# Two modulated transformer layers with softmax and linear attention and expert routing

A Trainium2 kernel in raw Bass, and a series of changes to it. Each change is traced through the code, then its result is given.

The kernel fills five instruction queues, `PE`, `VE`, `SC`, `GP` and `SP`, and `Queue.play` replays each on its engine with the waits that `need` kept and one semaphore increment per item. Layer 0 runs causal softmax attention over 128 units (8 batches times 16 heads), then routes tokens to 8 experts with top-2; layer 1 runs linear attention, then 16 experts with top-4. Activations stay in `X`, while scores, projections and expert products pass through eight PSUM banks whose last reader is kept in `free`. An op is ordered by the tickets given to it, each a semaphore and a count; a DMA group adds 16 per transfer, so its last ticket stands for all its transfers. A wait that a queue has already made is not emitted again, because `seen` remembers the highest value per semaphore.

## The inputs

The reference program's inputs, by name, type and shape:

~~~text
L0_attn_x: float32 [8, 256, 256]
L0_attn_Wq: float32 [256, 2048]
L0_attn_Wk: float32 [256, 512]
L0_attn_Wv: float32 [256, 512]
L0_attn_Wo: float32 [2048, 256]
L0_attn_gq: float32 [128]
L0_attn_gk: float32 [128]
L0_ffn_gate_w: float32 [8, 256]
L0_ffn_w1: float32 [8, 176, 256]
L0_ffn_w2: float32 [8, 256, 176]
L0_ffn_w3: float32 [8, 176, 256]
L0_ffn_sw1: float32 [176, 256]
L0_ffn_sw2: float32 [256, 176]
L0_ffn_sw3: float32 [176, 256]
L0_ffn_expert_bias: float32 [8]
L0_c: float32 [8, 256]
L0_wmod: float32 [256, 1536]
L1_attn_w_q: float32 [128, 256]
L1_attn_w_k: float32 [128, 256]
L1_attn_w_v: float32 [128, 256]
L1_attn_w_o: float32 [256, 128]
L1_attn_gate: float32 [1]
L1_attn_M: float32 [128, 128]
L1_attn_z: float32 [128]
L1_ffn_norm_w: float32 [256]
L1_ffn_gate_w: float32 [16, 256]
L1_ffn_gate_b: float32 [16]
L1_ffn_w1: float32 [16, 512, 256]
L1_ffn_b1: float32 [16, 512]
L1_ffn_w2: float32 [16, 256, 256]
L1_ffn_b2: float32 [16, 256]
L1_c: float32 [8, 256]
L1_wmod: float32 [256, 1536]
~~~

## The kernel

This version passes the check below. Parts that the changes do not touch are left out, as marked.

~~~python
import numpy as np
import concourse.bass as bass
from concourse import mybir
from contextlib import ExitStack
ALU = mybir.AluOpType
ACT = mybir.ActivationFunctionType
AXX = mybir.AxisListType.X
F32 = mybir.dt.float32
BF16 = mybir.dt.bfloat16
U32 = mybir.dt.uint32
I32 = mybir.dt.int32
NB, NT = 8, 16
REG = 2048 + 128
MOE = {0: dict(E=8, K=2, NBLK=39), 1: dict(E=16, K=4, NBLK=79)}
class Queue:
    def __init__(self, sem):
        self.items, self.sem, self.count, self.seen = [], sem, 0, {}
    def op(self, fn, *waits):
        self.count += 1
        self.items.append((self.need(waits), fn, (self.sem, 1)))
        return (self.sem, self.count)
    def dma(self, fn, group, *waits):
        group[1] += 16
        self.items.append((self.need(waits), fn, (group[0], 16)))
        return (group[0], group[1])
    def need(self, waits):
        out = []
        for w in waits:
            if w is None:
                continue
            sem, val = w
            if self.seen.get(id(sem), 0) < val:
                self.seen[id(sem)] = val
                out.append((sem, val))
        return out
    def play(self, eng):
        for needs, fn, (sem, n) in self.items:
            for s, v in needs:
                eng.wait_ge(s, v)
            fn(eng).then_inc(sem, n)
def build(nc, I, out):
    ctx = ExitStack()
    with ctx:
        def sb(name, shape, dt=F32):
            return ctx.enter_context(nc.sbuf_tensor(name, shape, dt))
        def sem(name):
            return ctx.enter_context(nc.semaphore(name))
        def group(name):
            return [sem(name), 0]
        PE, VE, SC, GP, SP = (Queue(sem(n)) for n in ("q_pe", "q_dve", "q_act", "q_pool", "q_sp"))
        bank = [ctx.enter_context(nc.psum_tensor(f"bank{i}", [128, 512], F32)) for i in range(8)]
        free = [None] * 8
        modD = [nc.dram_tensor(f"modD{l}", (8, 1536), F32, kind="Internal").ap() for l in range(2)]
        xsD = [nc.dram_tensor(f"xsD{l}", (128 + MOE[l]["E"] * REG, 256), BF16 if l == 0 else F32, kind="Internal").ap() for l in range(2)]
        ysD = [nc.dram_tensor(f"ysD{l}", (MOE[l]["NBLK"] * 128, 256), BF16 if l == 0 else F32, kind="Internal").ap() for l in range(2)]
        RA = sb("RA", [128, 16384])
        RB = sb("RB", [128, 8192])
        X = sb("X", [128, NT, 256])
        BC = sb("BC", [128, 8, 1024])
        RC = sb("RC", [128, 6144])
        U = sb("U", [128, 4992])
# ... lines 62 to 67 left out
        def ra(a, n):
            return RA[:, a:a + n]
# ... lines 70 to 78 left out
        P = RB[:, 0:1152].rearrange("p (r n) -> p r n", r=3)
        PT = RB[:, 1152:1920].rearrange("p (r n) -> p r n", r=2)
        OT = RB[:, 1920:2432].rearrange("p (r n) -> p r n", r=2)
# ... lines 82 to 84 left out
        wmod = [BC[:, :, :].rearrange("p b n -> p (b n)")[:, 3072 * l:3072 * l + 3072].rearrange("p (c n) -> p c n", c=2) for l in range(2)]
        ident = sb("ident", [128, 128])
        cb16 = sb("cb16", [128, 128 * 4], BF16)
        identb, triadd, ustrict, ones_b = (cb16[:, 128 * i:128 * i + 128] for i in range(4))
        mask1 = sb("mask1", [128, 384], BF16)
        onesf = sb("onesf", [128, 1])
        half = sb("half", [128, 16])
        iotaE = sb("iotaE", [128, 16])
        baseE = [sb(f"baseE{l}", [128, 16]) for l in range(2)]
        ecol = sb("ecol", [16, 4])
# ... lines 95 to 106 left out
        gat = sb("gat", [128, 4])
        g_c = group("d_const")
        g_w = group("d_wattn")
        g_m = group("d_wmod")
        g_x = group("d_x")
        g_l1 = group("d_l1small")
        g_sw = group("d_sw")
        g_bf = group("d_bf")
        def load(q, g, dst, src):
            return q.dma(lambda e: e.dma_start(dst, src), g)
        def rowbc(ap, n):
            return ap.rearrange("(a n) -> a n", a=1).partition_broadcast(n) if False else ap
        for l in range(2):
            t_wm = load(SP, g_m, wmod[l], I[f"L{l}_wmod"].rearrange("(c p) n -> p c n", c=2))
        cT = sb("cT", [128, 2, 2, 8])
        for l in range(2):
            t_wm = load(SP, g_m, cT[:, l, :, :], I[f"cT{l}"].rearrange("(c p) n -> p c n", c=2))
        for dst, name in ((ident[:, :], "ident"), (iotaE[:, :], "iotaE"),
                          (baseE[0][:, :], "base0"), (baseE[1][:, :], "base1"), (ecol[:, :], "ecol"),
                          (iotaB[:, :], "iotaB"), (rowB[0:1, :], "rowB")):
            load(SC, g_c, dst, I[name])
        for i, n in enumerate(("L0_attn_gq", "L0_attn_gk")):
            load(SC, g_c, gqk[:, i:i + 1], I[n].rearrange("(p a) -> p a", a=1))
        t_c = load(SC, g_c, ebias[:, :], I["L0_ffn_expert_bias"].rearrange("(a n) -> a n", a=1).broadcast_to([128, 8]))
        g_cb = group("d_cb16")
        load(GP, g_cb, cb16[:, :], I["cb16"])
        t_cb = load(GP, g_cb, mask1[:, :], I["mask1"])
        x_v = I["L0_attn_x"].rearrange("b (t p) d -> p (b t) d", p=128)
        t_x = []
        g_xs = [group(f"d_x{i}") for i in range(4)]
        for i in range(4):
            t_x += [load(SC, g_xs[i], X[:, 4 * i:4 * i + 4, :], x_v[:, 4 * i:4 * i + 4, :])] * 4
        load(SP, g_w, Wk, I["L0_attn_Wk"].rearrange("(c p) n -> p c n", c=2))
        load(SP, g_w, Wv, I["L0_attn_Wv"].rearrange("(c p) n -> p c n", c=2))
        load(SP, g_w, Wq, I["L0_attn_Wq"].rearrange("(c p) n -> p c n", c=2))
        t_w = load(SP, g_w, Wo, I["L0_attn_Wo"].rearrange("(h p) n -> p h n", p=128))
        load(SP, g_sw, sw13[:, :, :], I["sw13"].rearrange("(c p) n -> p c n", c=2))
        load(SP, g_sw, sw2[:, :, :], I["sw2"].rearrange("(c p) n -> p c n", c=2))
        t_sw = load(SP, g_sw, gw0[:, :, :], I["gw0"].rearrange("(c p) n -> p c n", c=2))
        load(GP, g_bf, w13[:, :, :, :].rearrange("p c e n -> p c (e n)"), I["w13"].rearrange("(c p) n -> p c n", c=2))
        t_bf = load(GP, g_bf, w2[:, :, :, :].rearrange("p c e n -> p c (e n)"), I["w2"].rearrange("(c p) n -> p c n", c=2))
        load(SP, g_l1, gw1[:, :, :], I["gw1"].rearrange("(c p) n -> p c n", c=2))
        load(SP, g_l1, gb1[:, :], I["L1_ffn_gate_b"].rearrange("(a n) -> a n", a=1).broadcast_to([128, 16]))
        load(SP, g_l1, nw[:, :], I["nw"])
        load(SP, g_l1, Mz[:, 0:128], I["L1_attn_M"])
        load(SP, g_l1, Mz[:, 128:129], I["L1_attn_z"].rearrange("(p a) -> p a", a=1))
        t_l1 = load(SP, g_l1, gat[:, 0:1], I["L1_attn_gate"].rearrange("(a n) -> a n", a=1).broadcast_to([128, 1]))
        t_k = VE.op(lambda e: e.memset(onesf[:, :], 1.0))
        t_k = VE.op(lambda e: e.memset(half[:, :], -0.5))
        t_gk = VE.op(lambda e: e.tensor_tensor(gqk[:, 2:3], gqk[:, 0:1], gqk[:, 1:2], ALU.mult), t_c)
        bhD = nc.dram_tensor("bhD", (3, 16, 768), BF16, kind="Internal").ap()
        bb = RA[0:16, 10240:11008]
        bh = RA[0:16, 11008:12160].bitcast(BF16).rearrange("p (s n) -> p s n", s=3)
        g_bb, g_bh, g_b3 = group("d_bb"), group("d_bh"), group("d_b3")
        SP.dma(lambda e: e.dma_start(bb[:, 0:512], I["b1"]), g_bb)
        t = SP.dma(lambda e: e.dma_start(bb[:, 512:768], I["L1_ffn_b2"]), g_bb)
        for s in range(3):
            t = VE.op(lambda e, s=s: e.tensor_copy(bh[:, s, :], bb), t)
# ... lines 165 to 176 left out
        t_sT = VE.op(lambda e: e.tensor_tensor(sT[:, :, :, :], th[:, :, :, :], cT[:, :, :, :], ALU.mult), t)
        g_bc = [group(f"d_bc{b}") for b in range(8)]
        g_md = group("d_modD")
        t_modT, t_md = [], []
        for l in range(2):
            for j in range(4):
                def f(e, l=l, j=j):
                    for c in range(2):
                        m = e.matmul(bank[l][:, 8 * j:8 * j + 8], wmod[l][:, c, 128 * j:128 * j + 128], sT[:, l, c, :], start=(c == 0), stop=(c == 1))
                    return m
# ... lines 187 to 192 left out
                def f(e, l=l, n=n, k=k):
                    for c in range(2):
                        m = e.matmul(bank[k][0:8, :], sT[:, l, c, :], wmod[l][:, c, 512 * n:512 * n + 512], start=(c == 0), stop=(c == 1))
                    return m
# ... lines 197 to 211 left out
        def load_bc(l, b, *waits):
            return SP.dma(lambda e: e.dma_start(BC[:, b, :], modD[l][b:b + 1, 512:1536].broadcast_to([128, 1024])), g_bc[b], *waits)
# ... lines 214 to 219 left out
        xn_free = [None, None]
        def rsqrt(dst, src, n, *waits):
            return GP.op(lambda e: e.tensor_tensor(dst, src, half[:, 0:n], ALU.pow), t_k, *waits)
        def layernorm(j):
            t = VE.op(lambda e: e.bn_stats(st6[:, j, :], X[:, j, :]), t_X[j])
            t = VE.op(lambda e: e.bn_aggr(mv[:, j, :], st6[:, j, :]), t)
            t = VE.op(lambda e: e.tensor_scalar(rs[:, j, 0:1], mv[:, j, 1:2], 1e-5, None, ALU.add), t)
            t = rsqrt(rs[:, j, 1:2], rs[:, j, 0:1], 1, t)
            return VE.op(lambda e: e.tensor_scalar(xn[:, j % 2, :], X[:, j, :], mv[:, j, 0:1], rs[:, j, 1:2], ALU.subtract, ALU.mult),
                         t, xn_free[j % 2])
        def transposed_h(l, b, bk, dst, dst_free):
            tx = [layernorm(2 * b), layernorm(2 * b + 1)]
            def f(e):
                for t in range(2):
                    for c in range(2):
                        m = e.transpose(bank[bk][:, c * 256 + t * 128:c * 256 + t * 128 + 128], xn[:, t, c * 128:c * 128 + 128], ident[:, :])
                return m
            tp = PE.op(f, *tx, free[bk], t_c)
            xn_free[0] = xn_free[1] = tp
            for c in range(2):
                t = SC.op(lambda e, c=c: e.activation(dst[:, c, :], bank[bk][:, c * 256:c * 256 + 256], ACT.Identity,
                                                      bias=modT[:, l, c, b:b + 1], scale=modT[:, l, 2 + c, b:b + 1]),
                          tp, t_modT[l], dst_free)
            free[bk] = t
            return t
        RT = [{}, {}]
        for l in range(2):
            E, K = MOE[l]["E"], MOE[l]["K"]
# ... lines 248 to 251 left out
            RT[l]["Macc"] = sb(f"Macc{l}", [128, NT + 1, E], BF16)
            RT[l]["g_s"] = [group(f"d_sc{l}_{i}") for i in range(4)]
            RT[l]["t_M"] = VE.op(lambda e, l=l: e.memset(RT[l]["Macc"][:, 0, :], 0.0))
        hh = sb("hh", [128, 2, 256])
        FB = U[:, 2752:4992]
        hhT = FB[:, 0:512].rearrange("p (r c n) -> p r c n", r=2, c=2)
        act = FB[:, 512:1216].rearrange("p (r n) -> p r n", r=2)
        xsc = FB[:, 1216:2240].rearrange("p (r n) -> p r n", r=2)
        YG = FB[:, 0:2048].rearrange("p (r k n) -> p r k n", r=2, k=4)
# ... lines 261 to 264 left out
        xsc_free = [[None], [None]]
        st = {}
        def ffn_a(l, j, bk):
            r = j % 2
            b = j // 2
            t = layernorm(j)
            t1 = GP.op(lambda e: e.tensor_tensor(hh[:, r, :], xn[:, r, :], BC[:, b, 512:768], ALU.mult), t, t_bc[b], *hh_free[r])
            xn_free[r] = t1
            t = GP.op(lambda e: e.tensor_tensor(hh[:, r, :], hh[:, r, :], BC[:, b, 256:512], ALU.add), t1)
            src = hh[:, r, :]
            if l == 1:
                s2 = rt[:, r, 0:1]
                t2 = SC.op(lambda e: e.activation(act[:, r, 0:256], hh[:, r, :], ACT.Square, accum_out=s2), t)
                t2 = VE.op(lambda e: e.tensor_scalar(rt[:, r, 1:2], s2, 1.0 / 256, 1e-5, ALU.mult, ALU.add), t2)
                t2 = rsqrt(rt[:, r, 2:3], rt[:, r, 1:2], 1, t2)
                src = xsc[:, r, 0:256]
                tn = VE.op(lambda e: e.tensor_scalar(src, hh[:, r, :], rt[:, r, 2:3], None, ALU.mult), t2, *xsc_free[r])
                ta = GP.op(lambda e: e.tensor_tensor(hh[:, r, :], hh[:, r, :], BC[:, b, 768:1024], ALU.mult), tn)
                t_X[j] = GP.op(lambda e: e.tensor_tensor(X[:, j, :], X[:, j, :], hh[:, r, :], ALU.add), ta)
                hh_free[r] = [t_X[j]]
                t = tn
            st[l, j, "h"] = t
            def f(e):
                for c in range(2):
                    m = e.transpose(bank[bk][:, c * 128:c * 128 + 128], src[:, c * 128:c * 128 + 128], ident[:, :])
                return m
            tp = PE.op(f, t, free[bk])
# ... lines 292 to 299 left out
        def ffn_b(l, j, bk):
            r = j % 2
            E, K = MOE[l]["E"], MOE[l]["K"]
            R = RT[l]
            gw = gw0 if l == 0 else gw1
            ps = bank[bk]
            def f(e):
                for c in range(2):
                    m = e.matmul(ps[:, 0:E], hhT[:, r, c, :], gw[:, c, :], start=(c == 0), stop=(c == 1))
                return m
# ... lines 310 to 326 left out
            if l == 1:
                tn = VE.op(lambda e: e.tensor_scalar(w[:, 3:4], v8[:, 0:1], -1.0, None, ALU.mult), t)
                te = SC.op(lambda e: e.activation(w[:, 40:44], v8[:, 0:4], ACT.Exp, bias=w[:, 3:4], accum_out=w[:, 4:5]), tn)
                te = VE.op(lambda e: e.reciprocal(w[:, 5:6], w[:, 4:5]), te)
                R["t_G"] = VE.op(lambda e: e.tensor_scalar(R["G"][:, j, :], w[:, 40:44], w[:, 5:6], None, ALU.mult), te)
            t = VE.op(lambda e: e.max_index(ri[:, r, :], v8, lg), t)
            t = VE.op(lambda e: e.tensor_copy(ixf, ri[:, r, :]), t)
            t = VE.op(lambda e: e.tensor_tensor(oh, iotaE[:, 0:E].unsqueeze(1).broadcast_to([128, K, E]),
                                                ixf[:, 0:K].unsqueeze(2).broadcast_to([128, K, E]), ALU.is_equal), t)
            t_oh = t
            t = VE.op(lambda e: e.tensor_reduce(pr, oh.rearrange("p k e -> p e k"), AXX, ALU.add), t)
            t2 = VE.op(lambda e: e.tensor_tensor(R["Macc"][:, j + 1, :], R["Macc"][:, j, :], pr, ALU.add), t, R["t_M"])
            def f(e):
                e.matmul(ps[:, 64:64 + E], ones_b, R["Macc"][:, j, :], start=True, stop=False)
                e.matmul(ps[:, 64:64 + E], ustrict, R["Mj"][:, r, :], start=False, stop=True)
                return e.matmul(ps[:, 128:129], ones_b, R["Macc"][:, j, 0:1], start=True, stop=True)
# ... lines 343 to 376 left out
            def f(e):
                for c in range(2):
                    m = e.matmul(ps[:, 0:352], hhT[:, r, c, :], sw13[:, c, :], start=(c == 0), stop=(c == 1))
                return m
# ... lines 381 to 386 left out
            def f(e):
                for c in range(2):
                    m = e.transpose(ps[0:88, c * 128:c * 128 + 128], act[:, r, c * 88:c * 88 + 88], ident[:, :])
                return m
            tp = PE.op(f, t)
            t = SC.op(lambda e: e.activation(actT[:, r, :, :], ps[0:88, 0:256].rearrange("p (c n) -> p c n", c=2), ACT.Copy, scale=0.5), tp)
            def f(e):
                for c in range(2):
                    m = e.matmul(ps[:, 256:512], actT[:, r, c, :], sw2[:, c, :], start=(c == 0), stop=(c == 1))
                return m
# ... lines 397 to 405 left out
        SCK = 128.0
        def att_h(b):
            old = qst.get(8 * b - 9, {}).get("mm")
            t_hT[b] = transposed_h(0, b, 6, hT[:, b % 2, :, :], old)
        def att_kv(b, t):
            r = b % 2
            ps = bank[6]
            def f(e):
                for c in range(2):
                    m = e.matmul(ps[:, :], hT[:, r, c, t * 128:t * 128 + 128], Wk[:, c, :], start=(c == 0), stop=(c == 1))
                return m
            tp = PE.op(f, t_hT[b], t_w, free[6])
            for g in range(4):
                ta = SC.op(lambda e, g=g: e.activation(junk[:, 0:128], ps[:, g * 128:g * 128 + 128], ACT.Square, accum_out=ss[:, t, g:g + 1]),
                           tp, (SC.sem, SC.count))
            tv = VE.op(lambda e: e.tensor_scalar(ss[:, t, 4:8], ss[:, t, 0:4], 1.0 / 128, 1e-6, ALU.mult, ALU.add), ta)
            tg = rsqrt(kr[:, t, 0:4], ss[:, t, 4:8], 4, tv)
            tk = VE.op(lambda e: e.tensor_tensor(kn[:, t, :].rearrange("p (g n) -> p g n", g=4), ps[:, :].rearrange("p (g n) -> p g n", g=4),
                                                 kr[:, t, 0:4].unsqueeze(2).broadcast_to([128, 4, 128]), ALU.mult), tg, kvs.get((b - 1, t, "tr")))
            def f(e):
                for g in range(4):
                    m = e.transpose(ps[:, g * 128:g * 128 + 128], kn[:, t, g * 128:g * 128 + 128], ident[:, :])
                return m
            tp = PE.op(f, tk)
            kvs[b, t, "tr"] = tp
            old = un.get((16 * (b - 1) - 1, "S"))
            kvs[b, t, "k"] = VE.op(lambda e: e.tensor_scalar(kT[:, r, :, t * 128:t * 128 + 128], ps[:, :].rearrange("p (g n) -> p g n", g=4),
                                                             gqk[:, 2:3], None, ALU.mult), tp, t_gk, old, t_bh)
            def f(e):
                for c in range(2):
                    m = e.matmul(ps[:, :], hT[:, r, c, t * 128:t * 128 + 128], Wv[:, c, :], start=(c == 0), stop=(c == 1))
                return m
            tp = PE.op(f, kvs[b, t, "k"])
            old = un.get((16 * (b - 1) - 1, "PV"))
            free[6] = kvs[b, t, "v"] = SC.op(lambda e: e.activation(Vt[:, r, t, :], ps[:, :], ACT.Copy), tp, old)
        junk = RB[:, 3968:4096]
        def att_q(p):
            b, h = p // 8, 2 * (p % 8)
            d = qst[p] = {}
            def f(e):
                for i in range(2):
                    for c in range(2):
                        m = e.matmul(bank[0][:, i * 256:i * 256 + 256], Wq[:, c, (h + i) * 128:(h + i) * 128 + 128], hT[:, b % 2, c, :],
                                     start=(c == 0), stop=(c == 1))
                return m
            d["mm"] = PE.op(f, t_hT[b], t_w, free[0])
            free[0] = d["q"] = VE.op(lambda e: e.tensor_copy(qT[:, p % 2, :, :].rearrange("p h n -> p (h n)"), bank[0][:, :]), d["mm"],
                                     un.get((2 * p - 3, "S")))
            d["sq"] = GP.op(lambda e: e.tensor_tensor(sq, qT[:, p % 2, :, :].rearrange("p h n -> p (h n)"),
                                                      qT[:, p % 2, :, :].rearrange("p h n -> p (h n)"), ALU.mult), d["q"],
                            qst.get(p - 1, {}).get("ss"))
        def att_ss(p):
            d = qst[p]
            def f(e):
                for n in range(4):
                    m = e.matmul(bank[7][:, n:n + 1], sq[:, n * 128:n * 128 + 128], onesf[:, :], start=True, stop=True)
                return m
            d["ss"] = PE.op(f, d["sq"], t_k, free[7])
            free[7] = t = VE.op(lambda e: e.tensor_scalar(qs[:, p % 2, 0:4], bank[7][:, 0:4], 128e-6, None, ALU.add), d["ss"])
            d["r"] = rsqrt(qs[:, p % 2, 4:8], qs[:, p % 2, 0:4], 4, t, un.get((2 * p - 3, "e")))
        def att_s(u):
            b, h = u // 16, u % 16
            p, i, r, g = u // 2, u % 2, b % 2, h // 4
            ps = bank[1 + u % 2]
            def f(e):
                q, k = qT[:, p % 2, i, :], kT[:, r, g, :]
                e.matmul(ps[:, 0:128], q[:, 0:128], k[:, 0:128], start=True, stop=False)
                e.matmul(ps[:, 0:128], identb, triadd, start=False, stop=True)
                e.matmul(ps[:, 128:384], q[:, 128:256], k[:, 0:256], start=True, stop=False)
                return e.matmul(ps[:, 256:384], identb, triadd, start=False, stop=True)
            un[u, "S"] = PE.op(f, t_cb, qst[p]["q"], kvs[b, 0, "k"], kvs[b, 1, "k"], free[1 + u % 2])
        def att_e(u):
            ps = bank[1 + u % 2]
            p, i, m = u // 2, u % 2, u % 3
            s = sm[:, m, :]
            rq = qs[:, p % 2, 4 + 2 * i:6 + 2 * i]
            t = VE.op(lambda e: e.tensor_reduce(s[:, 0:1], ps[:, 0:128], AXX, ALU.max), un[u, "S"])
            t = VE.op(lambda e: e.tensor_reduce(s[:, 1:2], ps[:, 128:384], AXX, ALU.max), un[u, "S"])
            t = VE.op(lambda e: e.scalar_tensor_tensor(s[:, 2:4], s[:, 0:2], -1.0, rq, ALU.mult, ALU.mult), t, qst[p]["r"])
            SC.op(lambda e: e.activation(P[:, m, 0:128], ps[:, 0:128], ACT.Exp, bias=s[:, 2:3], scale=rq[:, 0:1], accum_out=s[:, 4:5]),
                  t, un.get((u - 3, "T")))
            t = SC.op(lambda e: e.activation(P[:, m, 128:384], ps[:, 128:384], ACT.Exp, bias=s[:, 3:4], scale=rq[:, 1:2], accum_out=s[:, 5:6]))
            free[1 + u % 2] = un[u, "e"] = t
            t = VE.op(lambda e: e.reciprocal(s[:, 6:8], s[:, 4:6]), t)
            VE.op(lambda e: e.tensor_scalar(P[:, m, 0:128], P[:, m, 0:128], s[:, 6:7], None, ALU.mult), t)
            un[u, "P"] = VE.op(lambda e: e.tensor_scalar(P[:, m, 128:384], P[:, m, 128:384], s[:, 7:8], None, ALU.mult))
        def att_t(u):
            m = u % 3
            def f(e):
                for n in range(3):
                    k = e.transpose(bank[3][:, n * 128:n * 128 + 128], P[:, m, n * 128:n * 128 + 128], ident[:, :])
                return k
            un[u, "T"] = PE.op(f, un[u, "P"], free[3])
            free[3] = un[u, "PT"] = SC.op(lambda e: e.activation(PT[:, u % 2, :], bank[3][:, 0:384], ACT.Copy), un[u, "T"], un.get((u - 2, "PV")))
        def att_pv(u):
            b, h = u // 16, u % 16
            r, g = b % 2, h // 4
            def f(e):
                v = Vt[:, r, :, g * 128:g * 128 + 128]
                e.matmul(bank[4][:, 0:256], v[:, 0, :], PT[:, u % 2, 0:256], start=True, stop=False, skip_group_check=True)
                return e.matmul(bank[4][:, 128:256], v[:, 1, :], PT[:, u % 2, 256:384], start=False, stop=True, skip_group_check=True)
            un[u, "PV"] = PE.op(f, un[u, "PT"], free[4], kvs[b, 0, "v"], kvs[b, 1, "v"])
            free[4] = un[u, "O"] = VE.op(lambda e: e.tensor_copy(OT[:, u % 2, :], bank[4][:, 0:256]), un[u, "PV"], un.get((u - 2, "W")))
        def att_w(u):
            b, h = u // 16, u % 16
            def f(e):
                for t in range(2):
                    m = e.matmul(bank[5][:, t * 256:t * 256 + 256], OT[:, u % 2, t * 128:t * 128 + 128], Wo[:, h, :],
                                 start=(h == 0 and t == 0), stop=(h == 15), skip_group_check=True)
                return m
            un[u, "W"] = PE.op(f, un[u, "O"], free[5])
        def att_res(l, b, bk, tp):
            for t in range(2):
                j = 2 * b + t
                tt = VE.op(lambda e, t=t: e.tensor_tensor(xn[:, t, :], bank[bk][:, t * 256:t * 256 + 256], BC[:, b, 0:256], ALU.mult),
                           tp, t_bc[b], xn_free[t])
                free[bk] = tt
                t_X[j] = VE.op(lambda e, t=t, j=j: e.tensor_tensor(X[:, j, :], X[:, j, :], xn[:, t, :], ALU.add), tt)
                xn_free[t] = t_X[j]
# ... lines 525 to 527 left out
        NU = 128
        for u in range(-4, NU + 17):
# ... lines 530 to 538 left out
            if 0 <= u - 1 < NU:
                att_w(u - 1)
                if (u - 1) % 16 == 15:
                    att_res(0, (u - 1) // 16, 5, un[u - 1, "W"])
            if 0 <= u < NU:
                att_pv(u)
# ... lines 545 to 562 left out
        def spread(l):
            E, K, NBLK = (MOE[l][k] for k in ("E", "K", "NBLK"))
            R = RT[l]
            w = WK[:, 2304:2704]
            wb = sb(f"spb{l}", [16, 160], BF16)
            wi = sb(f"spi{l}", [16, 8], I32)
            ps = bank[0]
            Mt = R["Macc"][:, NT, :]
            def f(e):
                e.matmul(ps[0:E, 0:1], Mt, ones_b[:, 0:1], start=True, stop=True)
                return e.matmul(ps[0:1, 16:16 + E], ones_b[:, 0:1], Mt, start=True, stop=True)
            tp = PE.op(f, R["t_M"], free[0])
            zi = sb(f"zi{l}", [1, 16], I32)
            t0 = VE.op(lambda e: e.tensor_tensor(zi[0:1, 0:E], ps[0:1, 16:16 + E], baseE[l][0:1, 0:E], ALU.add), tp)
            t = VE.op(lambda e: e.tensor_scalar(wi[0:E, 0:1], ps[0:E, 0:1], 127.0, None, ALU.add), tp)
            t = VE.op(lambda e: e.tensor_scalar(wi[0:E, 1:2], wi[0:E, 0:1], 7, None, ALU.logical_shift_right), t)
            t = VE.op(lambda e: e.tensor_copy(w[0:E, 0:1], wi[0:E, 1:2]), t)
            t = VE.op(lambda e: e.tensor_scalar(wb[0:E, 0:128], ones_b[0:E, :], w[0:E, 0:1], None, ALU.mult), t, t_cb)
            def f(e):
                e.matmul(ps[0:E, 40:41], ustrict[0:E, 0:E], wb[0:E, 0:1], start=True, stop=True)
                return e.matmul(ps[:, 64:64 + E], wb[0:E, 0:128], ustrict[0:E, 0:E], start=True, stop=True)
            tp = PE.op(f, t, t0)
            VE.op(lambda e: e.tensor_copy(w[0:E, 1:2], ps[0:E, 40:41]), tp)
            t = VE.op(lambda e: e.tensor_tensor(w[0:E, 2:3], ps[0:E, 40:41], w[0:E, 0:1], ALU.add), tp)
            tb = VE.op(lambda e: e.scalar_tensor_tensor(w[:, 16:16 + E], ps[:, 64:64 + E], -128.0, baseE[l][:, 0:E], ALU.mult, ALU.add), tp)
            free[0] = tb
            t = VE.op(lambda e: e.scalar_tensor_tensor(w[0:E, 3:4], w[0:E, 1:2], -128.0, ecol[0:E, 1 + l:2 + l], ALU.mult, ALU.add), t)
            VE.op(lambda e: e.tensor_scalar(w[0:E, 80:160], iotaB[0:E, :], w[0:E, 1:2], None, ALU.is_ge), t)
            t = VE.op(lambda e: e.tensor_scalar(w[0:E, 160:240], iotaB[0:E, :], w[0:E, 2:3], None, ALU.is_ge))
            t = VE.op(lambda e: e.tensor_tensor(w[0:E, 240:320], w[0:E, 80:160], w[0:E, 160:240], ALU.subtract), t)
            def f(e):
                e.matmul(ps[0:1, 0:80], w[0:E, 3:4], w[0:E, 240:320], start=True, stop=True)
                e.matmul(ps[0:1, 80:160], onesf[0:E, :], w[0:E, 240:320], start=True, stop=True)
                return e.matmul(ps[0:1, 160:240], ecol[0:E, 0:1], w[0:E, 240:320], start=True, stop=True)
# ... lines 597 to 610 left out
            R["yu"] = yu
            g_z = group(f"d_z{l}")
            zx = U[:, 4096:4352]
            t_z = GP.op(lambda e: e.memset(zx, 0.0), *R["t_s"].values())
            z = zx if l == 1 else zx[:, 0:128].bitcast(BF16)
            SP.dma(lambda e: e.dma_start(xsD[l][0:128, :], z), g_z, t_z)
            for ex in range(E):
                def f(e, ex=ex):
                    r = e.value_load(zi[0:1, ex:ex + 1], min_val=128, max_val=128 + E * REG - 128)
                    return e.dma_start(xsD[l][bass.ds(r, 128), :], z)
                tz = SP.dma(f, g_z, t0)
            return bi, t_bi, tz, t_yu
        def BCw(l, n):
            return scr[:, 0:n].rearrange("p (n e) -> p n e", e=MOE[l]["E"])
        WK = U
        scr = WK[:, 1280:2304]
        XB = WK[:, 0:768].rearrange("p (r n) -> p r n", r=3)
        XT = WK[:, 768:1280].rearrange("p (r c n) -> p r c n", r=2, c=2)
        AA, AB, AC = (WK[:, 1280 + 512 * i:1792 + 512 * i].rearrange("p (r n) -> p r n", r=2) for i in range(3))
        AT = WK[:, 2816:3328].rearrange("p (r c n) -> p r c n", r=2, c=2)
        YB = WK[:, 3328:4096].rearrange("p (r n) -> p r n", r=3)
        fr = {}
        def experts(l, bi, t_bi, t_rows, t_wts, bias=None):
            E, K, NBLK = (MOE[l][k] for k in ("E", "K", "NBLK"))
            dt = BF16 if l == 0 else F32
            H = 176 if l == 0 else 256
            HC = H // 2
            gl = [group(f"d_xb{l}_{i}") for i in range(3)]
            gs = [group(f"d_yb{l}_{i}") for i in range(3)]
            idt = identb if l == 0 else ident[:, :]
            d = {}
            def view(t, r, n):
                return t[:, r, 0:n] if l == 1 else t[:, r, 0:(n + 1) // 2].bitcast(BF16)
            def ld(n):
                def f(e):
                    r = e.value_load(bi[0:1, 1, n:n + 1], min_val=0, max_val=E * REG)
                    return e.dma_start(view(XB, n % 3, 256), xsD[l][bass.ds(r, 128), :])
                d[n, "ld"] = SP.dma(f, gl[n % 3], t_bi, *t_rows, d.get((n - 3, "xt")))
            def s1(n):
                ps = bank[0 + n % 2] if l == 1 else bank[0 + n % 2][:, :].bitcast(BF16)
                bk = n % 2
                def f(e):
                    for c in range(2):
                        m = e.transpose(ps[:, c * 128:c * 128 + 128], view(XB, n % 3, 256)[:, c * 128:c * 128 + 128], idt)
                    return m
# ... lines 656 to 663 left out
                free[bk] = d[n, "xT"] = t
            def s2(n):
                bk = 2 + n % 2
                ps = bank[bk]
# ... lines 668 to 670 left out
                def f(e):
                    r = e.value_load(bi[0:1, 0, n:n + 1], min_val=0, max_val=E - 1)
                    if l == 1:
                        e.matmul(ps[:, :], ones_b[0:3, :], B1[0:3, bass.ds(r, 1), :].rearrange("p a n -> p (a n)"), start=True, stop=False)
                    for c in range(2):
                        w = w13[:, c, bass.ds(r, 1), :] if l == 0 else W1[:, bass.ds(r, 1), c, :]
                        m = e.matmul(ps[:, 0:2 * H], xt[:, c * 128:c * 128 + 128], w.rearrange("p a n -> p (a n)"),
                                     start=(c == 0 and l == 0), stop=(c == 1))
                    return m
# ... lines 680 to 699 left out
                def f(e):
                    for c in range(2):
                        m = e.transpose(ps[0:HC, c * 128:c * 128 + 128], ac[:, c * HC:c * HC + HC], idt)
                    return m
# ... lines 704 to 715 left out
                def f(e):
                    r = e.value_load(bi[0:1, 0, n:n + 1], min_val=0, max_val=E - 1)
                    if l == 1:
                        e.matmul(ps[:, 0:256], ones_b[0:3, :], B2[0:3, bass.ds(r, 1), :].rearrange("p a n -> p (a n)"), start=True, stop=False)
                    for c in range(2):
                        w = w2[:, c, bass.ds(r, 1), :] if l == 0 else W2[:, bass.ds(r, 1), c, :]
                        m = e.matmul(ps[:, 0:256], at[0:HC, c * 128:c * 128 + 128], w.rearrange("p a n -> p (a n)"),
                                     start=(c == 0 and l == 0), stop=(c == 1))
                    return m
# ... lines 725 to 745 left out
        def combine(l, yu, t_yu, t_y, after):
            E, K, NBLK = (MOE[l][k] for k in ("E", "K", "NBLK"))
            gg = [group(f"d_yg{l}_{i}") for i in range(2)]
            R = RT[l]
            for j in range(NT):
# ... lines 751 to 753 left out
                for k in range(K):
                    t = GP.dma(lambda e, k=k, j=j, yg=yg: e.indirect_dma_start(yg[:, k, :], None, ysD[l], bass.IndirectOffsetOnAxis(yu[:, j, k:k + 1], 0)),
                               gg[r], t_yu, *t_y, *yg_free[r])
                acc = YG[:, r, 0, :] if l == 1 else YG[:, r, 1, :]
# ... lines 758 to 766 left out
                after(j)
        g_w1 = group("d_w1")
        g_wl = group("d_wl")
        SP.dma(lambda e: e.dma_start(wqkv, I["wqkv"].rearrange("(c p) n -> p c n", c=2)), g_wl, t_att0)
        t_wl = SP.dma(lambda e: e.dma_start(wo1, I["wo1"]), g_wl)
        for q in range(4):
            t_w1 = SP.dma(lambda e, q=q: e.dma_start(RA[:, 4096 * q:4096 * q + 4096], I["w1"][:, 4096 * q:4096 * q + 4096]), g_w1, t_att0,
                          (VE.sem, VE.count), (SC.sem, SC.count), (GP.sem, GP.count))
        for q in range(2):
            t_w1 = SP.dma(lambda e, q=q: e.dma_start(RB[:, 4096 * q:4096 * q + 4096], I["w2b"][:, 4096 * q:4096 * q + 4096]), g_w1)
        bi, t_bi, tz, t_yu = spread(0)
        t_y = experts(0, bi, t_bi, [tz] + list(RT[0]["t_s"].values()), [t_bf, t_yu])
        def after0(j):
            if j % 2:
                b = j // 2
                t_bc[b] = load_bc(1, b, t_X[j], t_X[j - 1])
# ... lines 783 to 787 left out
        V1 = WK[:, 1536:1794].rearrange("p (r n) -> p r n", r=2)
        A1 = WK[:, 1794:2178]
        o1 = WK[:, 2178:2434].rearrange("p (r n) -> p r n", r=2)
        O1T = WK[:, 2434:2690]
        dn = sb("dn", [128, 2, 8])
        t_v1 = VE.op(lambda e: e.memset(V1[:, :, 128:129], 1.0))
        L = {}
        def l1_attn(b):
            th = transposed_h(1, b, 0, h1[:, :, :], L.get("h1"))
            def f(e):
                for i in range(2):
                    for c in range(2):
                        m = e.matmul(bank[1][:, i * 256:i * 256 + 256], wqkv[:, c, i * 128:i * 128 + 128], h1[:, c, :], start=(c == 0), stop=(c == 1))
                return m
            tq = PE.op(f, th, free[1], t_l1, t_wl)
            def f(e):
                for t in range(2):
                    for c in range(2):
                        m = e.matmul(bank[2][:, t * 128:t * 128 + 128], h1[:, c, t * 128:t * 128 + 128], wqkv[:, c, 256:384], start=(c == 0), stop=(c == 1))
                return m
            tv = L["h1"] = PE.op(f, free[2])
            t = VE.op(lambda e: e.tensor_scalar(e1[:, :], bank[1][:, :], 0.0, None, ALU.min), tq)
            t = SC.op(lambda e: e.activation(e1[:, :], e1[:, :], ACT.Exp), t)
            free[1] = ts = VE.op(lambda e: e.scalar_tensor_tensor(s1T[:, :, :].rearrange("p a n -> p (a n)"), bank[1][:, :], 0.0, e1[:, :], ALU.max, ALU.add),
                                 t, L.get("num"))
            free[2] = tv = SC.op(lambda e: e.activation(V1[:, :, 0:128], bank[2][:, 0:256].rearrange("p (t n) -> p t n", t=2), ACT.Copy), tv, t_v1, L.get("num"))
            def f(e):
                e.matmul(bank[3][:, 0:256], s1T[:, 1, 0:128], s1T[:, 0, 0:256], start=True, stop=True)
                return e.matmul(bank[3][:, 256:384], s1T[:, 1, 128:256], s1T[:, 0, 128:256], start=True, stop=True)
            tp = PE.op(f, ts, free[3])
            free[3] = ta = VE.op(lambda e: e.tensor_tensor(A1[:, :], bank[3][:, 0:384], mask1[:, :], ALU.mult), tp, t_cb)
            tn = []
            for t in range(2):
                ps = bank[4 + t]
                def f(e, t=t, ps=ps):
                    e.matmul(ps[:, 256:385], s1T[:, 0, t * 128:t * 128 + 128], Mz[:, :], start=True, stop=True)
                    if t == 0:
                        return e.matmul(ps[:, 0:129], A1[:, 0:128], V1[:, 0, :], start=True, stop=True)
                    e.matmul(ps[:, 0:129], A1[:, 128:256], V1[:, 0, :], start=True, stop=False)
                    return e.matmul(ps[:, 0:129], A1[:, 256:384], V1[:, 1, :], start=False, stop=True)
                tp = PE.op(f, ta, tv, free[4 + t])
                D = dn[:, t, :]
                VE.op(lambda e, ps=ps, D=D: e.tensor_scalar(D[:, 0:1], ps[:, 384:385], 1e-6, None, ALU.add), tp)
# ... lines 831 to 838 left out
            def f(e):
                for t in range(2):
                    m = e.transpose(bank[3][:, t * 128:t * 128 + 128], o1[:, t, :], ident[:, :])
                return m
            tp = L["o1"] = PE.op(f, *tn, free[3])
            free[3] = t = SC.op(lambda e: e.activation(O1T[:, :], bank[3][:, 0:256], ACT.Copy), tp, L.get("O"))
            def f(e):
                for t in range(2):
                    m = e.matmul(bank[2][:, t * 256:t * 256 + 256], O1T[:, t * 128:t * 128 + 128], wo1[:, :], start=True, stop=True)
                return m
# ... lines 849 to 860 left out
        out_v = out.rearrange("b (t p) d -> p (b t) d", p=128)
        g_o = group("d_out")
        last = []
        def after1(j):
            last.append(SP.dma(lambda e: e.dma_start(out_v[:, j, :], X[:, j, :]), g_o, t_X[j]))
# ... lines 866 to 868 left out
        def _(eng):
            SP.play(eng)
            eng.wait_ge(*last[-1])
            for t in t_y:
                eng.wait_ge(*t)
        @block.scalar
        def _(eng):
            SC.play(eng)
        @block.vector
        def _(eng):
            VE.play(eng)
        @block.tensor
        def _(eng):
            PE.play(eng)
        @block.gpsimd
        def _(eng):
            GP.play(eng)
def consts():
    k = np.arange(128)
    c = {"ident": np.eye(128, dtype=np.float32)}
    tri = (k[None, :] > k[:, None]) * np.float32(-1e30)
    c["cb16"] = np.concatenate([np.eye(128), tri, k[None, :] > k[:, None], np.ones((128, 128))], 1).astype(np.float32)
    keep = (k[None, :] >= k[:, None]).astype(np.float32)
    c["mask1"] = np.concatenate([keep, np.ones((128, 128), np.float32), keep], 1).astype(np.float32)
    e = np.arange(16, dtype=np.float32)
    c["iotaE"] = np.tile(e, (128, 1))
    for l in range(2):
        c[f"base{l}"] = np.tile(128 + REG * e, (128, 1)).astype(np.float32)
    c["ecol"] = np.stack([e, 128 + REG * e, 128 + REG * e, e], 1).astype(np.float32)
    c["iotaB"] = np.tile(np.arange(80, dtype=np.float32), (16, 1))
    c["rowB"] = (128 * np.arange(80, dtype=np.float32))[None, :]
    return c
def kernel(**inputs):
    import concourse.bacc as _bacc
    from concourse.bass_utils import run_bass_kernel_spmd as _run
    a = {k: np.asarray(v) for k, v in inputs.items()}
    f = {k: a[k] for k in ("L0_attn_x", "L0_attn_Wq", "L0_attn_Wk", "L0_attn_Wv", "L0_attn_Wo", "L0_attn_gq", "L0_attn_gk",
                           "L0_ffn_expert_bias", "L0_wmod", "L1_wmod", "L1_attn_gate", "L1_attn_M", "L1_attn_z",
                           "L1_ffn_gate_b", "L1_ffn_b2")}
    f["cT0"], f["cT1"] = a["L0_c"].T, a["L1_c"].T
    f["gw0"], f["gw1"] = a["L0_ffn_gate_w"].T, a["L1_ffn_gate_w"].T
    f["sw13"] = np.concatenate([a["L0_ffn_sw1"], a["L0_ffn_sw3"]], 0).T
    f["sw2"] = a["L0_ffn_sw2"].T
    f["w13"] = np.concatenate([a["L0_ffn_w1"], a["L0_ffn_w3"]], 1).transpose(2, 0, 1).reshape(256, 8 * 352)
    f["w2"] = a["L0_ffn_w2"].transpose(2, 0, 1).reshape(176, 8 * 256)
    f["wqkv"] = np.concatenate([a["L1_attn_w_q"], a["L1_attn_w_k"], a["L1_attn_w_v"]], 0).T
    f["nw"] = a["L1_ffn_norm_w"].reshape(2, 128).T
    f["wo1"] = a["L1_attn_w_o"].T
    w1 = a["L1_ffn_w1"].reshape(16, 256, 2, 2, 128).transpose(4, 0, 3, 2, 1)
    f["w1"] = w1.reshape(128, 16384)
    f["w2b"] = a["L1_ffn_w2"].reshape(16, 256, 2, 128).transpose(3, 0, 2, 1).reshape(128, 8192)
# ... lines 920 to 923 left out
    for name, v in f.items():
        v = np.ascontiguousarray(v)
        arrays["in_" + name] = v
        ins[name] = nc.dram_tensor("in_" + name, v.shape, mybir.dt.from_np(v.dtype), kind="ExternalInput").ap()
    out = nc.dram_tensor("out_0", (8, 256, 256), F32, kind="ExternalOutput").ap()
# ... lines 929 to 932 left out
~~~

## The check

Each version is built for the chip and then run in the instruction-level simulator with its race detector on. The run must end, and the outputs must be finite and agree with the reference within bounds. A version can fail by a data race (a PSUM bank conflict among them), a semaphore race, a deadlock, NaN or inf, wrong values, a read of memory that it has not written, or a refusal by the build. The simulator fills memory that was never written with NaN and refuses most reads of bytes that still belong to an earlier tile.

## Change 1, to the kernel above

~~~diff
--- before.py
+++ after.py
@@ -577,7 +577,7 @@
             t = VE.op(lambda e: e.tensor_scalar(wi[0:E, 0:1], ps[0:E, 0:1], 127.0, None, ALU.add), tp)
             t = VE.op(lambda e: e.tensor_scalar(wi[0:E, 1:2], wi[0:E, 0:1], 7, None, ALU.logical_shift_right), t)
             t = VE.op(lambda e: e.tensor_copy(w[0:E, 0:1], wi[0:E, 1:2]), t)
-            t = VE.op(lambda e: e.tensor_scalar(wb[0:E, 0:128], ones_b[0:E, :], w[0:E, 0:1], None, ALU.mult), t, t_cb)
+            t = VE.op(lambda e: e.tensor_scalar(wb[0:E, 0:128], ones_b[0:E, :], w[0:E, 0:1], None, ALU.mult), t)
             def f(e):
                 e.matmul(ps[0:E, 40:41], ustrict[0:E, 0:E], wb[0:E, 0:1], start=True, stop=True)
                 return e.matmul(ps[:, 64:64 + E], wb[0:E, 0:128], ustrict[0:E, 0:E], start=True, stop=True)
@@ -815,7 +815,7 @@
                 e.matmul(bank[3][:, 0:256], s1T[:, 1, 0:128], s1T[:, 0, 0:256], start=True, stop=True)
                 return e.matmul(bank[3][:, 256:384], s1T[:, 1, 128:256], s1T[:, 0, 128:256], start=True, stop=True)
             tp = PE.op(f, ts, free[3])
-            free[3] = ta = VE.op(lambda e: e.tensor_tensor(A1[:, :], bank[3][:, 0:384], mask1[:, :], ALU.mult), tp, t_cb)
+            free[3] = ta = VE.op(lambda e: e.tensor_tensor(A1[:, :], bank[3][:, 0:384], mask1[:, :], ALU.mult), tp)
             tn = []
             for t in range(2):
                 ps = bank[4 + t]
@@ -884,12 +884,14 @@
         def _(eng):
             GP.play(eng)
 def consts():
+    import ml_dtypes
+    bf = ml_dtypes.bfloat16
     k = np.arange(128)
     c = {"ident": np.eye(128, dtype=np.float32)}
     tri = (k[None, :] > k[:, None]) * np.float32(-1e30)
-    c["cb16"] = np.concatenate([np.eye(128), tri, k[None, :] > k[:, None], np.ones((128, 128))], 1).astype(np.float32)
+    c["cb16"] = np.concatenate([np.eye(128), tri, k[None, :] > k[:, None], np.ones((128, 128))], 1).astype(bf)
     keep = (k[None, :] >= k[:, None]).astype(np.float32)
-    c["mask1"] = np.concatenate([keep, np.ones((128, 128), np.float32), keep], 1).astype(np.float32)
+    c["mask1"] = np.concatenate([keep, np.ones((128, 128), np.float32), keep], 1).astype(bf)
     e = np.arange(16, dtype=np.float32)
     c["iotaE"] = np.tile(e, (128, 1))
     for l in range(2):
~~~

The change drops the `t_cb` wait from the `wb` product in `spread` and from the `A1` masking in `l1_attn`, and makes `consts` return `cb16` and `mask1` as bf16. Two things are to be checked: whether the VE reads of `ones_b` and `mask1` are still ordered after both `g_cb` loads, and whether the bf16 host arrays match in type and value what the GP loads put into `cb16` and `mask1`.

`g_cb` takes two GP loads of 16 each, so `t_cb` is 32, a count that only both complete transfers give. `att_s` still passes it to PE. The printed loop calls `att_pv(u)`, which indexes `un[u, "PT"]`; that entry is built from `un[u, "T"]`, `un[u, "P"]` and `un[u, "S"]`. Every `att_s` is therefore queued on PE ahead of `spread(0)` and `l1_attn`.

The Trainium skill (TensorE: Matmul & The Clock Gate) states that matmuls start and complete in program order, so a PE tick after `att_s` implies 32. VE waits on such a tick before `wb`, through `tp` on op `t0`, and before `A1`, through `tp = PE.op(f, ts, free[3])`. Both reads stay ordered.

The DRAM tensors take their type from `mybir.dt.from_np(v.dtype)`, so source and tile are both bf16 and the GP loads become plain copies. The entries are 0, 1 and -1e30. The first two are exact in bf16, and the third only has to drive an exponential to zero, so the values match in effect.

Verdict: it passes the check.

Result: the version passed the check.

## Change 2, on top of change 1

~~~diff
--- before.py
+++ after.py
@@ -121,16 +121,13 @@
         cT = sb("cT", [128, 2, 2, 8])
         for l in range(2):
             t_wm = load(SP, g_m, cT[:, l, :, :], I[f"cT{l}"].rearrange("(c p) n -> p c n", c=2))
-        for dst, name in ((ident[:, :], "ident"), (iotaE[:, :], "iotaE"),
+        for dst, name in ((ident[:, :], "ident"), (cb16[:, :], "cb16"), (mask1[:, :], "mask1"), (iotaE[:, :], "iotaE"),
                           (baseE[0][:, :], "base0"), (baseE[1][:, :], "base1"), (ecol[:, :], "ecol"),
                           (iotaB[:, :], "iotaB"), (rowB[0:1, :], "rowB")):
             load(SC, g_c, dst, I[name])
         for i, n in enumerate(("L0_attn_gq", "L0_attn_gk")):
             load(SC, g_c, gqk[:, i:i + 1], I[n].rearrange("(p a) -> p a", a=1))
         t_c = load(SC, g_c, ebias[:, :], I["L0_ffn_expert_bias"].rearrange("(a n) -> a n", a=1).broadcast_to([128, 8]))
-        g_cb = group("d_cb16")
-        load(GP, g_cb, cb16[:, :], I["cb16"])
-        t_cb = load(GP, g_cb, mask1[:, :], I["mask1"])
         x_v = I["L0_attn_x"].rearrange("b (t p) d -> p (b t) d", p=128)
         t_x = []
         g_xs = [group(f"d_x{i}") for i in range(4)]
@@ -473,7 +470,7 @@
                 e.matmul(ps[:, 0:128], identb, triadd, start=False, stop=True)
                 e.matmul(ps[:, 128:384], q[:, 128:256], k[:, 0:256], start=True, stop=False)
                 return e.matmul(ps[:, 256:384], identb, triadd, start=False, stop=True)
-            un[u, "S"] = PE.op(f, t_cb, qst[p]["q"], kvs[b, 0, "k"], kvs[b, 1, "k"], free[1 + u % 2])
+            un[u, "S"] = PE.op(f, qst[p]["q"], kvs[b, 0, "k"], kvs[b, 1, "k"], free[1 + u % 2])
         def att_e(u):
             ps = bank[1 + u % 2]
             p, i, m = u // 2, u % 2, u % 3
@@ -906,7 +903,7 @@
     a = {k: np.asarray(v) for k, v in inputs.items()}
     f = {k: a[k] for k in ("L0_attn_x", "L0_attn_Wq", "L0_attn_Wk", "L0_attn_Wv", "L0_attn_Wo", "L0_attn_gq", "L0_attn_gk",
                            "L0_ffn_expert_bias", "L0_wmod", "L1_wmod", "L1_attn_gate", "L1_attn_M", "L1_attn_z",
-                           "L1_ffn_gate_b", "L1_ffn_b2")}
+                           "L1_ffn_norm_w", "L1_ffn_gate_b", "L1_ffn_b2")}
     f["cT0"], f["cT1"] = a["L0_c"].T, a["L1_c"].T
     f["gw0"], f["gw1"] = a["L0_ffn_gate_w"].T, a["L1_ffn_gate_w"].T
     f["sw13"] = np.concatenate([a["L0_ffn_sw1"], a["L0_ffn_sw3"]], 0).T
~~~

The change loads `cb16` and `mask1` from the SC queue under `g_c`, removes `g_cb` and the `t_cb` wait in `att_s`, and adds `L1_ffn_norm_w` to the inputs. Two things are to be checked: whether source and tile dtypes agree for the two loads now issued by SC, and whether every PE and VE reader of `cb16` and `mask1` is ordered after `g_c` reaches `t_c`.

In the version it starts from, `consts` already returns both arrays as `bf`, and `from_np(v.dtype)` carries that type to DRAM; the tiles are declared `BF16`. The copies therefore convert nothing. The Trainium skill (DMA: Bandwidth & Descriptors) reserves casts for GpSimd, and plain copies may come from SC.

`g_c` now collects nine loads in the loop, two for `gqk` and one for `ebias`: 12 × 16 = 192, the value in `t_c`, reached only when all twelve have landed. On VE, `t_gk` waits on `t_c` ahead of everything but two memsets, so `wb` and `A1` stand behind that wait in the same queue.

On PE, `att_s` waits on `kvs[b, 0, "k"]`, a VE op queued after `t_gk`. `spread` waits on `R["t_M"]`, also a VE tick behind `t_gk`, and `ffn_b` works on tiles whose `ffn_a` transposes wait, through GP, on `layernorm` ticks. All readers follow 192. The added input key only brings one more host array and its DRAM tensor.

Verdict: it passes the check.

Result: the version passed the check.

## Change 3, to the kernel above

~~~diff
--- before.py
+++ after.py
@@ -577,7 +577,7 @@
             t = VE.op(lambda e: e.tensor_scalar(wi[0:E, 0:1], ps[0:E, 0:1], 127.0, None, ALU.add), tp)
             t = VE.op(lambda e: e.tensor_scalar(wi[0:E, 1:2], wi[0:E, 0:1], 7, None, ALU.logical_shift_right), t)
             t = VE.op(lambda e: e.tensor_copy(w[0:E, 0:1], wi[0:E, 1:2]), t)
-            t = VE.op(lambda e: e.tensor_scalar(wb[0:E, 0:128], ones_b[0:E, :], w[0:E, 0:1], None, ALU.mult), t, t_cb)
+            t = VE.op(lambda e: e.tensor_scalar(wb[0:E, 0:128], ones_b[0:E, :], w[0:E, 0:1], None, ALU.mult), t)
             def f(e):
                 e.matmul(ps[0:E, 40:41], ustrict[0:E, 0:E], wb[0:E, 0:1], start=True, stop=True)
                 return e.matmul(ps[:, 64:64 + E], wb[0:E, 0:128], ustrict[0:E, 0:E], start=True, stop=True)
@@ -815,7 +815,7 @@
                 e.matmul(bank[3][:, 0:256], s1T[:, 1, 0:128], s1T[:, 0, 0:256], start=True, stop=True)
                 return e.matmul(bank[3][:, 256:384], s1T[:, 1, 128:256], s1T[:, 0, 128:256], start=True, stop=True)
             tp = PE.op(f, ts, free[3])
-            free[3] = ta = VE.op(lambda e: e.tensor_tensor(A1[:, :], bank[3][:, 0:384], mask1[:, :], ALU.mult), tp, t_cb)
+            free[3] = ta = VE.op(lambda e: e.tensor_tensor(A1[:, :], bank[3][:, 0:384], mask1[:, :], ALU.mult), tp)
             tn = []
             for t in range(2):
                 ps = bank[4 + t]
~~~

The change removes the `t_cb` wait from the VE op that writes `wb` in `spread` and from the VE op that writes `A1` in `l1_attn`. Two things are to be checked: whether the `wb` op's read of `ones_b` is ordered after the `cb16` load through its remaining waits, and whether the `A1` op's read of `mask1` is ordered after the `mask1` load through earlier waits.

The first VE op in `spread` that touches PSUM, `t0`, waits on `tp = PE.op(f, R["t_M"], free[0])`, and `wb` follows it on VE, behind the chain in `t` that starts from the same `tp`. On the PE queue that op stands behind every `att_s`: the loop's `att_pv(u)` indexes `un[u, "PT"]`, which goes back through `un[u, "P"]` to `un[u, "S"]`, and the loop ends before `spread(0)`. `att_s` makes PE wait for `t_cb`. Since PE matmuls complete in issue order, the increment behind `tp` cannot occur before that wait has passed, so `ones_b` has landed when `wb` reads it.

`t_cb` is the ticket of the second load in `g_cb`: 16 for `cb16` plus 16 for `mask1`, 32 in all. The sum is reached only when both transfers are complete, so the PE wait covers `mask1` too. The `A1` op waits on `tp = PE.op(f, ts, free[3])`, a PE op queued later still, which carries the same guarantee to VE. Neither read can meet an unfinished load.

Verdict: it passes the check.

Result: the version passed the check.

## Change 4, on top of change 2

~~~diff
--- before.py
+++ after.py
@@ -271,7 +271,7 @@
             src = hh[:, r, :]
             if l == 1:
                 s2 = rt[:, r, 0:1]
-                t2 = SC.op(lambda e: e.activation(act[:, r, 0:256], hh[:, r, :], ACT.Square, accum_out=s2), t)
+                t2 = SC.op(lambda e: e.activation(act[:, r, 0:256], src, ACT.Square, accum_out=s2), t)
                 t2 = VE.op(lambda e: e.tensor_scalar(rt[:, r, 1:2], s2, 1.0 / 256, 1e-5, ALU.mult, ALU.add), t2)
                 t2 = rsqrt(rt[:, r, 2:3], rt[:, r, 1:2], 1, t2)
                 src = xsc[:, r, 0:256]
@@ -903,7 +903,7 @@
     a = {k: np.asarray(v) for k, v in inputs.items()}
     f = {k: a[k] for k in ("L0_attn_x", "L0_attn_Wq", "L0_attn_Wk", "L0_attn_Wv", "L0_attn_Wo", "L0_attn_gq", "L0_attn_gk",
                            "L0_ffn_expert_bias", "L0_wmod", "L1_wmod", "L1_attn_gate", "L1_attn_M", "L1_attn_z",
-                           "L1_ffn_norm_w", "L1_ffn_gate_b", "L1_ffn_b2")}
+                           "L1_ffn_gate_b", "L1_ffn_b2")}
     f["cT0"], f["cT1"] = a["L0_c"].T, a["L1_c"].T
     f["gw0"], f["gw1"] = a["L0_ffn_gate_w"].T, a["L1_ffn_gate_w"].T
     f["sw13"] = np.concatenate([a["L0_ffn_sw1"], a["L0_ffn_sw3"]], 0).T
~~~

The change makes the `ACT.Square` lambda in `ffn_a` name its input `src` in place of `hh[:, r, :]`, and takes `L1_ffn_norm_w` out of the copied inputs. Two things are to be checked: whether nothing in `build` reads `L1_ffn_norm_w` from `I`, and whether `src` denotes `hh[:, r, :]` when `Queue.play` calls that lambda.

The layer 1 norm weight reaches the chip as `f["nw"]`, which is computed from `a["L1_ffn_norm_w"]`, and `build` loads it with `I["nw"]`. Removing the name from `f` restores the list of the kernel above and takes away only a host array and its DRAM tensor, which nothing in `build` reads.

The lambda given to `SC.op` is stored in `items` and called later by `Queue.play`, after `ffn_a` has returned. `src` is a local of `ffn_a`, and the closure looks it up at that call. For `l == 1` it has been rebound by `src = xsc[:, r, 0:256]`. The Square thus reads `xsc`, not `hh`.

That slice is written for tile `j` by `tn`, which waits on `rsqrt`, which waits on this Square's sum, so the Square always reads it before its own tile is there. The printed writer before it is `tn` of tile `j - 2`; tiles 0 and 1 find older contents. `s2` is the square sum of other data, `rt[:, r, 2:3]` is a foreign scale, and each layer 1 row enters the gate and the experts wrongly scaled.

Verdict: it gives wrong values.

Result: the version gave wrong values.

~~~text
output 0 (8, 256, 256): relative error 1.261e+00 (under 2e-2 is asked for); farthest at (0, 31, 101): -74.53179931640625 for -5.963593482971191
~~~

## Change 5, on top of change 1

~~~diff
--- before.py
+++ after.py
@@ -121,7 +121,7 @@
         cT = sb("cT", [128, 2, 2, 8])
         for l in range(2):
             t_wm = load(SP, g_m, cT[:, l, :, :], I[f"cT{l}"].rearrange("(c p) n -> p c n", c=2))
-        for dst, name in ((ident[:, :], "ident"), (iotaE[:, :], "iotaE"),
+        for dst, name in ((ident[:, :], "ident"), (cb16[:, :], "cb16"), (mask1[:, :], "mask1"), (iotaE[:, :], "iotaE"),
                           (baseE[0][:, :], "base0"), (baseE[1][:, :], "base1"), (ecol[:, :], "ecol"),
                           (iotaB[:, :], "iotaB"), (rowB[0:1, :], "rowB")):
             load(SC, g_c, dst, I[name])
@@ -473,7 +473,7 @@
                 e.matmul(ps[:, 0:128], identb, triadd, start=False, stop=True)
                 e.matmul(ps[:, 128:384], q[:, 128:256], k[:, 0:256], start=True, stop=False)
                 return e.matmul(ps[:, 256:384], identb, triadd, start=False, stop=True)
-            un[u, "S"] = PE.op(f, t_cb, qst[p]["q"], kvs[b, 0, "k"], kvs[b, 1, "k"], free[1 + u % 2])
+            un[u, "S"] = PE.op(f, qst[p]["q"], kvs[b, 0, "k"], kvs[b, 1, "k"], free[1 + u % 2])
         def att_e(u):
             ps = bank[1 + u % 2]
             p, i, m = u // 2, u % 2, u % 3
~~~

The change adds loads of `cb16` and `mask1` on the SC queue under `g_c`, keeps the GP loads of both under `g_cb`, and drops the `t_cb` wait from `att_s`. Two things are to be checked: whether the SC and GP writes of `cb16` and `mask1` are ordered against each other, and whether every PE and VE read of those tiles is ordered after both `g_c` and `g_cb` complete.

`load(SC, g_c, dst, I[name])` now writes `cb16[:, :]` as the second item of the SC loop, and `load(GP, g_cb, cb16[:, :], I["cb16"])` writes the same bytes. Neither call passes a wait, so `need` returns an empty list for both. The SC copy never waits for `d_cb16` to reach 16, and the GP copy never waits for `d_const`. The Trainium skill (DMA: Bandwidth & Descriptors) states that two DMAs are ordered only by a wait on the first one's completion semaphore. These are two unordered writes of `cb16`, and `mask1` repeats the fault one load later.

The reads hold a second fault. `g_c` counts 12 × 16 = 192 in `t_c`, and readers follow that, but `t_cb` is no longer handed to any op, so nothing orders the GP write of `cb16` before the first reads in `att_s`. This is met later, because both `cb16` copies start without waits while the reads stand behind 192.

Both copies carry identical bytes, so either order leaves the same values; the race detector's rule is what breaks.

Verdict: it fails with a data race.

Result: the version failed with a data race.

~~~text
RaceCondition: Single-core race (core 0)
WRITE(cb16) without proper synchronization with prior op WRITE(cb16) that updates d_cb16 to 16, but this WRITE only waited on d_cb16 >= 0. Both are SDMA packets (numbered per (queue, engine) ring, over the whole run, in the order their producers registered them): prior is packets on SWDGE queue 0 (qPoolDynamic) engines 0,1,2,3,4,5,6,7,8,9,10,11,12,13,14,15 (#0 on engine 0); current is packets on HWDGE queue of Activation (qActDynamicHW) engines 0,1,2,3,4,5,6,7,8,9,10,11,12,13,14,15 (#1 on engine 0): different DMA queues, and nothing but a waited semaphore orders packets across queues. Remedy:  [cut]
[cut]
~~~
